# A change to a kernel

A Trainium2 kernel in raw Bass. Each change is traced through the code before it is run; then its result is given, and at the end why.

## The inputs

The reference program's inputs, by name, type and shape:

~~~text
x: float32 [8, 1024, 1024]
ctx_512: float32 [8, 64, 256]
L0_xattn_Wq: float32 [1024, 1024]
L0_xattn_Wkv_expand: float32 [2048, 256]
L0_xattn_Wout: float32 [1024, 1024]
L0_ffn_weight: bfloat16 [1024, 1024]
~~~

## The kernel

This version passes the check below. Parts that the changes do not touch are left out, as marked.

~~~python
from contextlib import ExitStack
import concourse.bass as bass
from concourse import mybir
F32 = mybir.dt.float32
F16 = mybir.dt.float16
BF16 = mybir.dt.bfloat16
U32 = mybir.dt.uint32
ALU = mybir.AluOpType
ACT = mybir.ActivationFunctionType
AX = mybir.AxisListType
ROWS_MAX = bass.bass_isa.ReduceOp.max
P = 128
HD = 64
LN_EPS = 1e-5
E4M3_MAX = 448.0
AMAX_TO = 2.0 ** 13
M_SCALE = 2.0 ** -20
N_SCALE = 2.0 ** -14
XN_SCALE = 2.0 ** 10
# ... lines 20 to 25 stand in the diff
MASKED = -3.0e38
def xattn_ffn_kernel(nc, x, ctx, Wq, Wkv, Wout, Wffn, out):
    B, S, H = x.shape
    SK, L = ctx.shape[1:]
    NH = H // HD
    NP = NH // 2
    CT = H // P
    LT = L // P
    TB = S // P
    T = B * TB
    KEYS = B * SK
    HALF = 512
# ... lines 38 to 40 left out
    with ExitStack() as scope:
        def sb(name, shape, dt):
            return scope.enter_context(nc.sbuf_tensor(name, shape, dt))
        def sem(name):
            return scope.enter_context(nc.semaphore(name))
        x1_dram = nc.dram_tensor("x1_scratch", [T * P, H], F32, kind="Internal").ap()
        kv_dram = nc.dram_tensor("kv_scratch", [2, P, 2 * NP, KEYS], F16, kind="Internal").ap()
        wq_stack = sb("wq_stack", [P, NH, H], F16)
        wo_t = sb("wo_t", [P, 2, NP, H], F16)
        m_buf = sb("m_buf", [P, 2, CT, H], F16)
        n_buf = sb("n_buf", [P, 2, NP, H], F16)
# ... lines 52 to 54 left out
        w8_raw = sb("w8_raw", [P, CT, H], BF16)
        tile_space = sb("tile_space", [P, 13, H], F32)
        xa = [tile_space[:, i, :] for i in (0, 1)]
        xr = [tile_space[:, i, :] for i in (2, 3)]
        xn = xa
        x1 = [tile_space[:, i, :] for i in (6, 7)]
        dev = xr
        sub = tile_space[:, 9, :]
# ... lines 63 to 69 left out
        xt_buf = [halves(i) for i in (5, 8)]
        pt_buf = [halves(i) for i in (10, 11)]
        xt_blocks = [blocks(i) for i in (5, 8)]
        pt_blocks = [blocks(i) for i in (10, 11)]
        ident = sb("ident", [P, P], F32)
        ident_bf = sb("ident_bf", [P, P], BF16)
# ... lines 76 to 80 left out
        to_f16 = sb("to_f16", [P, 4], F32)
        from_f16 = sb("from_f16", [P, 4], F32)
        score_scale = sb("score_scale", [P, 1], F32)
        out_scale = sb("out_scale", [P, 1], F32)
        small = sb("small", [P, 16], F32)
        stats_a = sb("stats_a", [P, 2, 6], F32)
        stats_b = sb("stats_b", [P, 2, 6], F32)
        mv_a = [sb(f"mv_a{i}", [P, 2], F32) for i in (0, 1)]
        mv_b = sb("mv_b", [P, 2], F32)
        veps = [sb(f"veps_x{i}", [P, 1], F32) for i in (0, 1)]
# ... lines 91 to 96 stand in the diff
        mean1 = sb("mean1", [P, T], F32)
# ... lines 98 to 105 stand in the diff
        ps_x = scope.enter_context(nc.psum_tensor("ps_x", [P, H], F32))
        ps_p = scope.enter_context(nc.psum_tensor("ps_p", [P, H], F32))
        def flat(t):
            return t[:].rearrange("p a b c -> p (a b c)")
        wq_f = flat(m_buf).bitcast(F32).rearrange("p (j c) -> p j c", c=H)
        wout_f = flat(n_buf).bitcast(F32).rearrange("p (a c) -> p a c", c=H)
        wkv_f = tile_space[:, 8:12, :].rearrange("p a (b l) -> p (a b) l", l=L)
        ctx_f = tile_space[:, 12, :].rearrange("p (a l) -> p a l", l=L)
        wkv_t = tile_space[:, 4:8, :].rearrange("p (a q) r -> p a (q r)", a=LT)
        ctx_t = tile_space[:, 3, :].rearrange("p (a k) -> p a k", a=LT)
# ... lines 116 to 154 left out
        got_xr = [sem("got_xr0"), sem("got_xr1")]
# ... lines 156 to 162 left out
        p_lo = sem("p_lo")
# ... lines 164 to 166 left out
        grow_free = [sem("grow_free0"), sem("grow_free1")]
        s_full = sem("s_full")
# ... lines 169 to 171 left out
        o_full = sem("o_full")
        x1_ready = sem("x1_ready")
        a_stats = sem("a_stats")
        a_aggr = sem("a_aggr")
        b_stats = sem("b_stats")
        b_aggr = sem("b_aggr")
# ... lines 178 to 181 left out
        kept = sem("kept")
        mean_ready = sem("mean_ready")
        dev_ready = sem("dev_ready")
        x1_done = sem("x1_done")
        x1_stored = [sem("x1_stored0"), sem("x1_stored1")]
# ... lines 187 to 198 stand in the diff
        quant_ready = sem("quant_ready")
        g_done = sem("g_done")
        a_done = sem("a_done")
        got_x1 = [sem(f"got_x1_{i}") for i in range(8)]
# ... lines 203 to 205 left out
        r_ready = sem("r_ready")
        r_full = sem("r_full")
        rt_ready = sem("rt_ready")
        y_full = sem("y_full")
# ... lines 210 to 218 stand in the diff
        x2 = [tile_space[:, i, :] for i in range(X2)]
        flat_n = flat(n_buf)
        v_t, u_t, g_t, a_t = ([flat_n[:, i * 2048:(i + 1) * 2048].bitcast(F32) for i in (k, k + 1)] for k in (0, 2, 4, 6))
        r_t = [tile_space[:, 10, :].bitcast(BF16)[:, i * H:(i + 1) * H] for i in (0, 1)]
        rt_t = [tile_space[:, 11, :].bitcast(BF16)[:, i * H:(i + 1) * H] for i in (0, 1)]
        y_t = [tile_space[:, 12, :].bitcast(BF16)[:, i * H:(i + 1) * H] for i in (0, 1)]
        r_ps = [ps_x[:, 0:HALF].bitcast(BF16), ps_p[:, 0:HALF].bitcast(BF16)]
        y_ps = [ps_s, ps_o]
        slots0 = [ps_s, ps_o, ps_x, ps_p]
        USES0 = 13
        def is_step(tt, n):
# ... lines 230 to 235 stand in the diff
        block = scope.enter_context(nc.Block())
        def batch(eng, b, step, unroll=False):
            step(b, 0, 0, b * TB)
            if unroll:
                for tt in range(1, 5):
                    step(b, tt, tt % 2, b * TB + tt)
            else:
                with eng.Fori(0, 2) as j:
                    step(b, 2 * j + 1, 1, b * TB + 2 * j + 1)
                    step(b, 2 * j + 2, 0, b * TB + 2 * j + 2)
            for tt in range(5, TB):
                step(b, tt, tt % 2, b * TB + tt)
        @block.sync
        def _(sp):
# ... lines 250 to 262 left out
            for i in range(2):
                half = slice(4 * i, 4 * i + 4)
                sp.dma_start(wout_f[:, half, :], wout_rows[:, half, :]).then_inc(got_wout[i], 16)
            def load_x(to, got, t, e):
                sp.dma_start(to[e], x_rows[bass.ds(t * P, P), :]).then_inc(got[e], 16)
# ... lines 268 to 311 left out
            sp.wait_ge(p_lo, 1)
            turn_p(0, 0)
            sp.dma_start(w8_raw[:], Wffn.rearrange("(a p) c -> p a c", p=P)).then_inc(got_w8, 16)
            def next_k(b):
                sp.wait_ge(grow_full[1], uses(b - 1, 0, CT - 1) + 1)
# ... lines 317 to 319 left out
            def next_v(b):
                sp.wait_ge(grow_full[1], uses(b - 1, 1, CT - 1) + 1)
                load_v(lambda s, rows: kv_dram[s, rows, NP:NG, bass.ds(b * SK, SK)])
            def step(b, tt, e, t):
                known = isinstance(t, int)
                if not (known and t == 0):
                    sp.wait_ge(x1_ready, t + 1)
                    sp.dma_start(x1_dram[bass.ds((t - 1) * P, P), :], x1[1 - e]).then_inc(x1_stored[1 - e], 16)
                if is_step(tt, 0) and not (known and t >= T - TB):
                    next_k(b + 1)
                if is_step(tt, 5) and not (known and t >= T - TB):
                    next_v(b + 1)
                if not known or t + 2 < T:
                    sp.wait_ge(x_lo, t + 3)
                    if not known or t + 4 < T:
                        load_x(xa, got_xa, t + 4, e)
                    turn_x(t + 2, e)
                if not known or t + 1 < T:
# ... lines 338 to 347 stand in the diff
                sp.dma_start(x2[i], x1_dram[bass.ds(t * P, P), :]).then_inc(got_x1[i], 16)
            for t in range(2):
                load_x1(t, t)
            for e in range(2):
                sp.wait_ge(x1_stored[e], 16 * (T // 2))
            sp.wait_ge(x1_done, T)
# ... lines 354 to 371 left out
        def _(pool):
            nc.gpsimd.memset(ident[:], 0.0).then_inc(const_made, 1)
# ... lines 374 to 381 left out
            nc.gpsimd.tensor_copy(ident_bf[:], ident[:]).then_inc(const_made, 1)
            nc.gpsimd.memset(flat(v_diag), 0.0).then_inc(diag_zeroed, 1)
            for i in range(2):
                pool.wait_ge(amax_rows, i + 1)
                nc.gpsimd.partition_all_reduce(amax4_all[:, i:i + 1], amax4[:, i:i + 1], P, ROWS_MAX).then_inc(amax_done, 1)
            def inverse_deviation(t, e):
                pool.wait_ge(var_ready, t + 1)
# ... lines 389 to 400 stand in the diff
            pool.wait_ge(var1_ready, 1)
# ... lines 402 to 409 stand in the diff
                    nc.gpsimd.tensor_tensor(x2[i], x2[i], y_t[i % 2], ALU.add).then_inc(sum_ready, 1)
        @block.tensor
        def _(pe):
            use = [0]
# ... lines 414 to 421 left out
            to = next_slot()
            for lt in range(LT):
                for a in range(KEYS // P):
                    mm = nc.tensor.transpose(to[:, (lt * 4 + a) * P:(lt * 4 + a + 1) * P],
                                             ctx_f[:, a, lt * P:(lt + 1) * P], ident[:])
            mm.then_inc(turned, 1)
            def turn_wkv(q):
                pe.wait_ge(got_wkv[q], 16)
                to = next_slot()
                for lt in range(LT):
                    for a in range(4):
                        mm = nc.tensor.transpose(to[:, (lt * 4 + a) * P:(lt * 4 + a + 1) * P],
                                                 wkv_f[:, 4 * q + a, lt * P:(lt + 1) * P], ident[:])
                mm.then_inc(turned, 1)
            def expand(g2):
                to = next_slot()
                for half in range(2):
                    g = 2 * g2 + half
                    for lt in range(LT):
                        mm = nc.tensor.matmul(to[:, half * HALF:(half + 1) * HALF],
                                              wkv_t[:, lt, g * P:(g + 1) * P], ctx_t[:, lt, :],
                                              start=(lt == 0), stop=(lt == LT - 1))
                mm.then_inc(turned, 1)
# ... lines 445 to 450 left out
            def make_m(ct, n):
                to = grow_ps[ct % 2]
                if not is_step(n, 0):
                    pe.wait_ge(grow_free[ct % 2], n)
                for h in range(NH):
                    cols = to[:, h * SK:(h + 1) * SK]
                    w = wq_stack[:, h, ct * P:(ct + 1) * P]
                    nc.tensor.matmul(cols, w, k_hilo[:, h, :], start=True, stop=False)
                    mm = nc.tensor.matmul(cols, w, k_lohi[:, h, :], start=False, stop=True)
                mm.then_inc(grow_full[ct % 2], 1)
            def make_n(j, n):
                to = grow_ps[j % 2]
                pe.wait_ge(grow_free[j % 2], n)
                for i, (vs, ws) in enumerate(PASSES):
                    for half in range(2):
                        cols = slice(half * HALF, (half + 1) * HALF)
# ... lines 467 to 474 stand in the diff
                            mm = nc.tensor.matmul(to[:, cols], left[:, ls, c * P:(c + 1) * P], right[:, rs, c, cols],
                                                  start=(c == 0 and i == 0),
                                                  stop=(c == CT - 1 and i == len(PASSES) - 1))
                    if c == CT - 1:
                        mm.then_inc(full, 1)
                    weave(c + 1)
            def turn(to, tile, full, by=ident):
                for c in range(CT):
                    mm = nc.tensor.transpose(to[:, c * P:(c + 1) * P], tile[:, c * P:(c + 1) * P], by[:])
                mm.then_inc(full, 1)
            def turn_w8(a):
# ... lines 486 to 492 stand in the diff
                n_here = is_step(tt, 0)
                if n_here:
# ... lines 495 to 526 stand in the diff
                to = (ps_s, ps_o)[j % 2]
                for a in range(CT):
                    mm = nc.tensor.transpose(to[:, a * P:(a + 1) * P], wout_f[:, a, j * P:(j + 1) * P], ident[:])
                mm.then_inc(wt_full, 1)
            pe.wait_ge(turned_read, USES0)
# ... lines 532 to 537 left out
            for c in range(CT):
                make_m(c, c // 2)
                if c == 1:
                    pe.wait_ge(wout_sum, CT)
                if c >= 1:
                    turn_wout(c)
            pe.wait_ge(wt_free, NP - 1)
            for k in range(2):
# ... lines 546 to 554 stand in the diff
                if not first:
                    pe.wait_ge(rt_ready, t - 1)
                turn(r_ps[e], r_t[e], r_full, ident_bf)
            def linear(t, e, first, between=lambda: None):
                pe.wait_ge(rt_ready, t + 1)
                if not first:
                    pe.wait_ge(y_ready, t - 1)
                for c in range(CT):
                    for half in range(2):
                        cols = slice(half * HALF, (half + 1) * HALF)
                        mm = nc.tensor.matmul(y_ps[e][:, cols], rt_t[e][:, c * P:(c + 1) * P], w8_t[:, c, cols],
                                              start=(c == 0), stop=(c == CT - 1))
# ... lines 567 to 572 stand in the diff
            linear(0, 0, True, lambda: turn_r(1, 1, True))
            turn_r(2, 0, False)
            linear(1, 1, True)
            with pe.Fori(1, T // 2 - 1) as j:
                turn_r(2 * j + 1, 1, False)
# ... lines 578 to 584 left out
        def _(act):
            def copy_out(n, to):
                act.wait_ge(turned, n + 1)
                nc.scalar.activation(to, slots0[n % 4][:].rearrange("p (a k) -> p a k", a=2),
                                     ACT.Copy).then_inc(turned_read, 1)
            def split_wq_hi(i):
                pairs = slice(2 * i, 2 * i + 2)
                nc.scalar.activation(wq_nat_hi[:, pairs, :], wq_f[:, pairs, :], ACT.Copy,
                                     scale=to_f16[:, 0:1]).then_inc(wq_hi, 1)
# ... lines 594 to 610 left out
            for i in range(2):
                part = slice(4 * i, 4 * i + 4)
                nc.scalar.activation(k_hi_t[:, part, :], k_f[:, part, :], ACT.Copy, scale=to_f16[:, 1:2]).then_inc(k_hi, 1)
# ... lines 614 to 623 left out
            def take_n(c, n):
                act.wait_ge(grow_full[c % 2], n + 1)
                nc.scalar.activation(n_buf[:, 0, c, :], grow_ps[c % 2][:], ACT.Copy,
                                     scale=N_SCALE).then_inc(grow_hi[c % 2], 1)
            def take_m(c, n):
                act.wait_ge(grow_full[c % 2], n + 1)
                nc.scalar.activation(m_buf[:, 0, c, :], grow_ps[c % 2][:], ACT.Copy,
                                     scale=M_SCALE).then_inc(grow_hi[c % 2], 1)
            def x_high(t, e):
# ... lines 633 to 635 left out
                nc.scalar.activation(x_rows2[:, 0, :], xn[e], ACT.Copy, scale=XN_SCALE).then_inc(x_hi, 1)
            def p_high(t):
                act.wait_ge(p_ready, t + 1)
                if not is_step(t, 0):
                    act.wait_ge(p_turned, 16 * t)
                nc.scalar.activation(p_rows2[:, 0, :], pr, ACT.Copy, scale=P_SCALE).then_inc(p_hi, 1)
            def exponentials(t):
                act.wait_ge(s_read, t + 1)
                nc.scalar.activation(ex, sub, ACT.Exp, scale=score_scale[:]).then_inc(exp_done, 1)
# ... lines 645 to 656 stand in the diff
                                     ACT.Copy).then_inc(w8_read, 1)
            def step(b, tt, e, t):
                known = isinstance(t, int)
                last = known and t >= T - TB
                grow_n = lambda c: take_n(c, uses(b, 1, c))
                if is_step(tt, 0):
                    if known and t == 0:
                        act.wait_ge(kv_stored, 64)
                    for c in range(2):
                        grow_n(c)
                if not (known and t == 0):
                    deviations(t - 1, 1 - e)
# ... lines 669 to 678 stand in the diff
                if last and tt >= 1:
                    copy_w8(tt - 1)
                if not known or t + 1 < T:
                    exponentials(t + 1)
                grow = is_step(tt, TB - 2) and not last
                grow_m = lambda c: take_m(c, uses(b + 1, 0, c))
                if grow:
                    grow_m(0)
                    grow_m(1)
                if not known or t + 1 < T:
                    p_high(t + 1)
                if grow:
                    for c in range(2, CT):
                        grow_m(c)
            def take_wout(j):
                act.wait_ge(wt_full, j + 1)
                nc.scalar.activation(wo_t[:, 0, j, :], (ps_s, ps_o)[j % 2][:], ACT.Copy,
                                     scale=to_f16[:, 2:3]).then_inc(wt_hi, 1)
            act.wait_ge(scales_made, 3)
            for c in range(CT):
# ... lines 699 to 701 left out
                take_wout(c)
                if c == 4:
                    x_high(0, 0)
            x_high(1, 1)
# ... lines 706 to 717 stand in the diff
                    act.wait_ge(g_done, t - 1)
                nc.scalar.activation(u_t[e], x2[i], ACT.Identity, bias=quant_b20[:, bass.ds(t, 1)],
                                     scale=quant_a20[:, bass.ds(t, 1)]).then_inc(u_ready, 1)
                if e == 0 and not is_step(t, 0):
                    if not first:
                        act.wait_ge(a_done, t - 1)
                    nc.scalar.activation(v_t[e], x2[i], ACT.Identity, bias=quant_b[:, bass.ds(t, 1)],
                                         scale=quant_a[:, bass.ds(t, 1)]).then_inc(v_ready, 1)
            def copy_rt(t, e, first):
# ... lines 727 to 729 left out
                nc.scalar.activation(rt_t[e], r_ps[e], ACT.Copy).then_inc(rt_ready, 1)
            def scaled(t, e, first):
# ... lines 732 to 734 left out
                nc.scalar.activation(y_t[e], y_ps[e][:], ACT.Copy, scale=small[:, 8:9]).then_inc(y_ready, 1)
# ... lines 736 to 756 left out
        def _(dve):
            steps = [0]
            def then(ins):
                steps[0] += 1
                ins.then_inc(dve_step, 1)
                dve.wait_ge(dve_step, steps[0])
            def powers(cols, n):
# ... lines 764 to 768 left out
                nc.vector.reciprocal(to_f16[:, cols], from_f16[:, cols]).then_inc(scales_made, 1)
                dve.wait_ge(scales_made, n)
            for i in range(4):
                dve.wait_ge(got_wq[i], 16)
                nc.vector.tensor_reduce(small[:, 4 + i:5 + i], wq_f[:, 2 * i:2 * i + 2, :], AX.XY, ALU.max,
                                        apply_absolute_value=True).then_inc(dve_step, 1)
# ... lines 775 to 816 left out
            def p_low(t):
                dve.wait_ge(p_hi, t + 1)
                nc.vector.scalar_tensor_tensor(out=p_rows2[:, 1, :], in0=pr, scalar=P_SCALE, in1=p_rows2[:, 0, :],
                                               op0=ALU.mult, op1=ALU.subtract).then_inc(p_lo, 1)
            def variance(t, e):
                dve.wait_ge(got_xa[e], (t - e) * 8 + 16)
                for half in range(2):
                    nc.vector.bn_stats(stats_a[:, half, :], xa[e][:, half * HALF:(half + 1) * HALF]).then_inc(a_stats, 1)
                dve.wait_ge(a_stats, 2 * t + 2)
                nc.vector.memset(wait_carrier[:], 0.0)
                nc.vector.bn_aggr(mv_a[e][:], stats_a[:].rearrange("p a b -> p (a b)")).then_inc(a_aggr, 1)
                dve.wait_ge(a_aggr, t + 1)
                nc.vector.tensor_scalar(veps[e][:], mv_a[e][:, 1:2], LN_EPS, None, ALU.add).then_inc(var_ready, 1)
            def normalise(t, e):
                dve.wait_ge(rstd_ready, t + 1)
                nc.vector.tensor_scalar(xn[e], xa[e], mv_a[e][:, 0:1], rstd[e][:], ALU.subtract,
                                        ALU.mult).then_inc(xn_ready, 1)
# ... lines 834 to 837 left out
            def mask_scores(t):
                dve.wait_ge(s_full, t + 1)
                nc.vector.tensor_tensor(heads(ps_s[:]), heads(ps_s[:]),
                                        causal[:].unsqueeze(1).to_broadcast([P, NH, SK]), ALU.add).then_inc(masked, 1)
            def maxima(t, masks=None):
                if masks is None:
                    dve.wait_ge(s_full, t + 1)
                else:
                    dve.wait_ge(masked, masks)
                nc.vector.tensor_reduce(hmax[:], heads(ps_s[:]), AX.X, ALU.max).then_inc(max_done, 1)
                dve.wait_ge(max_done, t + 1)
                nc.vector.tensor_tensor(heads(sub), heads(ps_s[:]), across(hmax[:]), ALU.subtract).then_inc(s_read, 1)
            def sums(t):
                dve.wait_ge(exp_done, t + 1)
                nc.vector.tensor_reduce(hsum[:], heads(ex), AX.X, ALU.add).then_inc(sum_done, 1)
            def probabilities(t):
# ... lines 854 to 856 left out
                nc.vector.tensor_tensor(heads(pr), heads(ex), across(hinv[:]), ALU.mult).then_inc(p_ready, 1)
            def residual(t, e, stored=True):
                dve.wait_ge(o_full, t + 1)
                dve.wait_ge(got_xr[e], (t - e) * 8 + 16)
                if stored:
                    dve.wait_ge(x1_stored[e], (t - e) * 8)
                nc.vector.scalar_tensor_tensor(out=x1[e], in0=ps_o[:], scalar=out_scale[:], in1=xr[e], op0=ALU.mult,
                                               op1=ALU.add).then_inc(x1_ready, 1)
            def statistics(t, e):
                dve.wait_ge(x1_ready, t + 2)
                for half in range(2):
                    nc.vector.bn_stats(stats_b[:, half, :], x1[e][:, half * HALF:(half + 1) * HALF]).then_inc(b_stats, 1)
                dve.wait_ge(b_stats, 2 * t + 2)
                nc.vector.memset(wait_carrier[:], 0.0)
                nc.vector.bn_aggr(mv_b[:], stats_b[:].rearrange("p a b -> p (a b)")).then_inc(b_aggr, 1)
                dve.wait_ge(b_aggr, t + 1)
                nc.vector.tensor_scalar(neg_mean[e][:], mv_b[:, 0:1], -1.0, None, ALU.mult).then_inc(mean_ready, 1)
                nc.vector.tensor_copy(mean1[:, bass.ds(t, 1)], mv_b[:, 0:1]).then_inc(kept, 1)
                nc.vector.tensor_scalar(var1[:, bass.ds(t, 1)], mv_b[:, 1:2], LN_EPS, None, ALU.add).then_inc(kept, 1)
# ... lines 876 to 898 stand in the diff
                ahead = not known or t + 2 < T
                here = is_step(tt, 0)
                grow_n = lambda c: take_n(c, uses(b, 1, c))
                grow_m = lambda c: take_m(c, uses(b + 1, 0, c))
                if not (known and t == 0):
                    residual(t - 1, 1 - e, stored=not (known and t < 3))
                if here:
                    grow_n(0)
                if not (known and t == 0):
# ... lines 908 to 914 left out
                if not (known and t == 0):
                    peak(t - 1, 1 - e)
                if ahead:
                    normalise(t + 2, e)
                if here:
                    grow_n(3)
                if ahead:
                    x_low(t + 2, e)
# ... lines 923 to 930 stand in the diff
                        maxima(t + 1, masks=b + 2)
                    else:
                        maxima(t + 1)
                    sums(t + 1)
                grow = is_step(tt, TB - 2) and not last
                if grow:
                    grow_m(0)
                if not known or t + 1 < T:
                    probabilities(t + 1)
                if grow:
                    grow_m(1)
                if not known or t + 1 < T:
                    p_low(t + 1)
# ... lines 944 to 963 stand in the diff
                                               in1=wo_t[:, 0, j, :], op0=ALU.mult, op1=ALU.subtract).then_inc(wt_free, 1)
            dve.wait_ge(wout_sum, CT)
            nc.vector.tensor_reduce(amax4[:, 2:3], wout_sums[:], AX.X, ALU.add).then_inc(amax_rows, 1)
            powers(slice(2, 4), 3)
            then(nc.vector.tensor_scalar(out_scale[:], from_f16[:, 2:3], from_f16[:, 3:4],
                                         1.0 / (N_SCALE * P_SCALE), ALU.mult, ALU.mult))
            for c in range(CT):
# ... lines 971 to 982 left out
            nc.vector.scalar_tensor_tensor(out=v_lo_t, in0=v_f, scalar=to_f16[:, 3:4], in1=v_hi_t, op0=ALU.mult,
                                           op1=ALU.subtract).then_inc(v_split, 1)
            dve.wait_ge(kv_stored, 32)
            mask_scores(0)
            maxima(0, masks=1)
            sums(0)
# ... lines 989 to 1008 stand in the diff
            then(nc.vector.scalar_tensor_tensor(out=quant_b[:], in0=mean1[:], scalar=-1.0, in1=quant_a[:], op0=ALU.mult,
                                                op1=ALU.mult))
            nc.vector.tensor_scalar(small[:, 8:9], small[:, 6:7], small[:, 4:5], None, ALU.mult).then_inc(dve_step, 1)
            nc.vector.tensor_scalar(quant_a20, quant_a[:], ROUND_SHIFT, None, ALU.mult).then_inc(dve_step, 1)
            steps[0] += 2
            dve.wait_ge(dve_step, steps[0])
            nc.vector.tensor_scalar(quant_b20, quant_b[:], ROUND_SHIFT, None, ALU.mult).then_inc(quant_ready, 1)
            def constant_g(t, e, first=False):
# ... lines 1017 to 1019 left out
                nc.vector.tensor_scalar(g_t[e].bitcast(U32), u_t[e].bitcast(U32), EXPONENT_BITS, HALF_BIT,
                                        ALU.bitwise_and, ALU.bitwise_or).then_inc(g_done, 1)
            def value_v(t, i, first=False):
# ... lines 1023 to 1025 left out
                nc.vector.tensor_scalar(v_t[1], x2[i], quant_a[:, bass.ds(t, 1)], quant_b[:, bass.ds(t, 1)], ALU.mult,
                                        ALU.add).then_inc(v_odd, 1)
            def rounded(t, e, first=False):
# ... lines 1029 to 1031 left out
                nc.vector.scalar_tensor_tensor(out=r_t[e], in0=g_t[e], scalar=ROUND_LEAST, in1=a_t[e], op0=ALU.max,
                                               op1=ALU.subtract).then_inc(r_ready, 1)
            def two_tiles(base, i, before, last=False):
# ... lines 1035 to 1038 left out
                nc.vector.scalar_tensor_tensor(out=a_t[0], in0=g_t[0], scalar=ROUND_LEAST, in1=v_t[0], op0=ALU.max,
                                               op1=ALU.add).then_inc(a_done, 1)
# ... lines 1041 to 1048 left out
                nc.vector.scalar_tensor_tensor(out=a_t[1], in0=g_t[1], scalar=ROUND_LEAST, in1=v_t[1], op0=ALU.max,
                                               op1=ALU.add).then_inc(a_done, 1)
# ... lines 1051 to 1054 left out
            nc.vector.tensor_scalar(v_t[0], x2[0], quant_a[:, 0:1], quant_b[:, 0:1], ALU.mult, ALU.add).then_inc(v_ready, 1)
# ... lines 1056 to 1082 left out
~~~

## The check

Each version is built for the chip and then run in the instruction-level simulator with its race detector on. The run must end, and the outputs must be finite and agree with the reference within bounds. A version can fail by a data race, a semaphore race, a deadlock, NaN or inf, wrong values, a read of memory that it has not written, or a refusal by the build. The simulator fills memory that was never written with NaN and refuses most reads of bytes that still belong to an earlier tile.

## Change 1, to the kernel above

~~~diff
--- before.py
+++ after.py
@@ -20,6 +20,7 @@
 P_SCALE = 2.0 ** 14
 AMAX_FLOOR = 2.0 ** -40
 ROUND_SHIFT = 2.0 ** 20
+ROUND_UNDER = 2.0 ** 20 - 4.0
 ROUND_LEAST = 1.5 * 2.0 ** 14
 EXPONENT_BITS = 0x7F800000
 HALF_BIT = 0x00400000
@@ -91,6 +92,7 @@
         rstd = [sb(f"rstd_x{i}", [P, 1], F32) for i in (0, 1)]
         neg_mean = [sb(f"neg_mean{i}", [P, 1], F32) for i in (0, 1)]
         wait_carrier = sb("wait_carrier", [P, 1], F32)
+        w_amax = sb("w_amax", [P, CT], F32)
         hmax = sb("hmax", [P, NH], F32)
         hsum = sb("hsum", [P, NH], F32)
         hinv = sb("hinv", [P, NH], F32)
@@ -98,8 +100,10 @@
         var1 = sb("var1", [P, T], F32)
         rstd1 = sb("rstd1", [P, T], F32)
         peak1 = sb("peak1", [P, T], F32)
-        quant_a = sb("quant_a", [P, T], F32)
-        quant_b = sb("quant_b", [P, T], F32)
+        quant_ab = sb("quant_ab", [P, 2 * T], F32)
+        quant_a, quant_b = quant_ab[:, 0:T], quant_ab[:, T:2 * T]
+        w_spread = quant_ab[:, 0:P]
+        spread = tile_space[:, 9, 0:P]
         quant_a20, quant_b20 = ident[:, 0:T], ident[:, T:2 * T]
         ps_s = scope.enter_context(nc.psum_tensor("ps_s", [P, H], F32))
         ps_o = scope.enter_context(nc.psum_tensor("ps_o", [P, H], F32))
@@ -187,12 +191,17 @@
         var1_ready = sem("var1_ready")
         rstd1_ready = sem("rstd1_ready")
         got_w8 = sem("got_w8")
+        w_amax_part = sem("w_amax_part")
         w_amax_rows = sem("w_amax_rows")
-        w_amax_done = sem("w_amax_done")
+        w_amax_turned = sem("w_amax_turned")
         w_scale_made = sem("w_scale_made")
         w_quot = sem("w_quot")
+        w_value = sem("w_value")
+        w_magnitude = sem("w_magnitude")
         x_amax_rows = sem("x_amax_rows")
-        x_amax_done = sem("x_amax_done")
+        x_amax_turned = sem("x_amax_turned")
+        o_half = sem("o_half")
+        end_step = sem("end_step")
         w8_ready = sem("w8_ready")
         w8_full = sem("w8_full")
         w8_read = sem("w8_read")
@@ -210,9 +219,6 @@
         y_ready = sem("y_ready")
         sum_ready = sem("sum_ready")
         out_stored = [sem(f"out_stored{i}") for i in range(8)]
-        wq_flat = wq_stack[:].rearrange("p h c -> p (h c)")
-        w_tmp = [wq_flat[:, i * 2048:(i + 1) * 2048].bitcast(F32) for i in range(4)]
-        w8_q = [wq_flat[:, 8192 + i * H:8192 + (i + 1) * H].bitcast(BF16) for i in range(2)]
         w8_t = wo_t[:, 0].bitcast(BF16)
         w8_ps = [ps_p[:, 0:HALF].bitcast(BF16), ps_x[:, 0:HALF].bitcast(BF16)]
         X2 = 8
@@ -230,6 +236,8 @@
             return isinstance(tt, int) and tt == n
         QUAD = CT // 2
         grow_ps = [ps_p, ps_x]
+        AMAX_AT = {(0, 5): (0, 1), (0, 7): (2, 3), (1, 5): (4, 5), (1, 7): (6, 7)}
+        QUANT_AT = {(3 + a // 2, 2 + a % 2 * 2): a for a in range(CT)}
         def uses(b, grown, c):
             return b * CT + grown * QUAD + c // 2
         PASSES = ((0, 0), (0, 1), (1, 0))
@@ -338,10 +346,8 @@
                     sp.wait_ge(p_lo, t + 2)
                     load_x(xr, got_xr, t + 1, 1 - e)
                     turn_p(t + 1, 1 - e)
-            batch(sp, 0, step)
-            with sp.Fori(1, B - 1) as b:
-                batch(sp, b, step)
-            batch(sp, B - 1, step, unroll=True)
+            for b in range(B):
+                batch(sp, b, step, unroll=(b == B - 1))
             sp.wait_ge(x1_ready, T + 1)
             sp.dma_start(x1_dram[(T - 1) * P:T * P, :], x1[(T - 1) % 2]).then_inc(x1_stored[(T - 1) % 2], 16)
             def load_x1(t, i):
@@ -389,12 +395,7 @@
                 nc.gpsimd.tensor_tensor(rstd[e][:], veps[e][:], minus_half[:, 0:1], ALU.pow).then_inc(rstd_ready, 1)
             pool.wait_ge(amax_rows, 3)
             nc.gpsimd.partition_all_reduce(amax4_all[:, 2:4], amax4[:, 2:4], P, ROWS_MAX).then_inc(amax_done, 1)
-            with pool.Fori(0, TB // 2) as j:
-                inverse_deviation(2 * j, 0)
-                inverse_deviation(2 * j + 1, 1)
-            pool.wait_ge(w_amax_rows, 1)
-            nc.gpsimd.partition_all_reduce(small[:, 1:2], small[:, 0:1], P, ROWS_MAX).then_inc(w_amax_done, 1)
-            with pool.Fori(TB // 2, T // 2) as j:
+            with pool.Fori(0, T // 2) as j:
                 inverse_deviation(2 * j, 0)
                 inverse_deviation(2 * j + 1, 1)
             old, new = slice(0, T - TB), slice(T - TB, T)
@@ -402,8 +403,6 @@
             nc.gpsimd.tensor_tensor(rstd1[:, old], var1[:, old], minus_half[:, old], ALU.pow).then_inc(rstd1_ready, 1)
             pool.wait_ge(var1_ready, 2)
             nc.gpsimd.tensor_tensor(rstd1[:, new], var1[:, new], minus_half[:, new], ALU.pow).then_inc(rstd1_ready, 1)
-            pool.wait_ge(x_amax_rows, 1)
-            nc.gpsimd.partition_all_reduce(small[:, 3:4], small[:, 2:3], P, ROWS_MAX).then_inc(x_amax_done, 1)
             with pool.Fori(0, T // X2) as q:
                 for i in range(X2):
                     pool.wait_ge(y_ready, q * X2 + i + 1)
@@ -467,8 +466,9 @@
                         mm = nc.tensor.matmul(to[:, cols], v_diag[:, vs, j, :], wo_t[:, ws, j, cols],
                                               start=(i == 0), stop=(i == len(PASSES) - 1))
                 mm.then_inc(grow_full[j % 2], 1)
-            def split_product(to, left, right, full, weave=lambda c: None):
+            def split_product(to, left, right, full, weave=lambda c: None, ready=lambda c: None):
                 for c in range(CT):
+                    ready(c)
                     for i, (ls, rs) in enumerate(PASSES):
                         for half in range(2):
                             cols = slice(half * HALF, (half + 1) * HALF)
@@ -486,7 +486,7 @@
                 pe.wait_ge(w8_ready, a + 1)
                 if a >= 2:
                     pe.wait_ge(w8_read, a - 1)
-                turn(w8_ps[a % 2], w8_q[a % 2], w8_full, ident_bf)
+                turn(w8_ps[a % 2], w8_raw[:, a, :], w8_full, ident_bf)
             def step(b, tt, e, t):
                 known = isinstance(t, int)
                 last = known and t >= T - TB
@@ -495,32 +495,46 @@
                     pe.wait_ge(got_v, 64 * b + 64)
                 if not known or t + 1 < T:
                     m_last = is_step(tt, TB - 1)
-                    if m_last:
-                        for k in range(2):
-                            pe.wait_ge(grow_free[k], uses(b + 1, 0, CT - 2) + (k == 0))
                     pe.wait_ge(x_turned, 16 * t + 32)
                     pe.wait_ge(s_read, t + 1)
                     def between(c):
                         if n_here and c < CT:
                             make_n(c, uses(b, 1, c))
-                        if m_last and c == CT - 1:
-                            pe.wait_ge(grow_free[1], uses(b + 1, 0, CT - 1) + 1)
+                    def m_chunk(c):
+                        if m_last:
+                            pe.wait_ge(grow_free[c % 2], uses(b + 1, 0, c) + 1)
                     between(0)
-                    split_product(ps_s, xt_buf[1 - e], m_buf, s_full, between)
+                    split_product(ps_s, xt_buf[1 - e], m_buf, s_full, between, m_chunk)
                 if last and tt >= 1:
                     turn_w8(tt - 1)
-                if n_here:
-                    for k in range(2):
-                        pe.wait_ge(grow_free[k], uses(b, 1, CT - 1) + 1)
+                if b == 2 and is_step(tt, 5):
+                    pe.wait_ge(w_amax_rows, 1)
+                    nc.tensor.transpose(ps_x[:, 0:P], w_spread, ident[:]).then_inc(w_amax_turned, 1)
                 pe.wait_ge(p_turned, 16 * t + 16)
                 pe.wait_ge(x1_ready, t + 1)
                 if is_step(tt, TB - 2) and not last:
                     pe.wait_ge(got_k, 128 * b + 256)
+                    if b == 2:
+                        pe.wait_ge(w_scale_made, 1)
+                    if b >= 3:
+                        pe.wait_ge(w8_ready, 2 * (b - 2))
                     def next_m(c):
                         make_m(c - 1, uses(b + 1, 0, c - 1))
                     split_product(ps_o, pt_buf[e], n_buf, o_full, next_m)
+                elif known and t == T - 1:
+                    for half in range(2):
+                        cols = slice(half * HALF, (half + 1) * HALF)
+                        for c in range(CT):
+                            for i, (ls, rs) in enumerate(PASSES):
+                                mm = nc.tensor.matmul(ps_o[:, cols], pt_buf[e][:, ls, c * P:(c + 1) * P],
+                                                      n_buf[:, rs, c, cols], start=(c == 0 and i == 0),
+                                                      stop=(c == CT - 1 and i == len(PASSES) - 1))
+                        mm.then_inc((o_half, o_full)[half], 1)
                 else:
-                    split_product(ps_o, pt_buf[e], n_buf, o_full)
+                    def n_chunk(c):
+                        if n_here:
+                            pe.wait_ge(grow_free[c % 2], uses(b, 1, c) + 1)
+                    split_product(ps_o, pt_buf[e], n_buf, o_full, ready=n_chunk)
             def turn_wout(j):
                 if j >= 2:
                     pe.wait_ge(wt_free, j - 1)
@@ -546,9 +560,8 @@
                 pe.wait_ge(grow_free[k], QUAD)
             pe.wait_ge(x_turned, 16)
             split_product(ps_s, xt_buf[0], m_buf, s_full)
-            with pe.Fori(0, B - 1) as b:
-                batch(pe, b, step)
-            batch(pe, B - 1, step, unroll=True)
+            for b in range(B):
+                batch(pe, b, step, unroll=(b == B - 1))
             turn_w8(CT - 1)
             def turn_r(t, e, first):
                 pe.wait_ge(r_ready, t + 1)
@@ -567,6 +580,8 @@
                     if c == CT // 2:
                         between()
                 mm.then_inc(y_full, 1)
+            pe.wait_ge(x_amax_rows, 1)
+            nc.tensor.transpose(ps_x[:, 0:P], spread, ident[:]).then_inc(x_amax_turned, 1)
             pe.wait_ge(w8_read, CT)
             pe.wait_ge(x1_ready, T + 1)
             turn_r(0, 0, True)
@@ -645,12 +660,15 @@
             def deviations(t, e):
                 act.wait_ge(mean_ready, t + 1)
                 nc.scalar.activation(dev[e], x1[e], ACT.Abs, bias=neg_mean[e][:]).then_inc(dev_ready, 1)
-            def quotients(a):
-                if a == 0:
-                    act.wait_ge(w_scale_made, 1)
-                else:
+            def quotients(a, b):
+                act.wait_ge(w_scale_made, 1)
+                act.wait_ge(grow_free[0], uses(b, 1, CT - 2) + 1)
+                if a > 0:
                     act.wait_ge(w8_ready, a)
-                nc.scalar.activation(w_tmp[0], w8_raw[:, a, :], ACT.Copy, scale=small[:, 5:6]).then_inc(w_quot, 1)
+                nc.scalar.activation(ps_p[:], w8_raw[:, a, :], ACT.Copy, scale=small[:, 5:6]).then_inc(w_quot, 1)
+            def w_magnitudes(a):
+                act.wait_ge(w_value, a + 1)
+                nc.scalar.activation(ps_x[:], ps_p[:], ACT.Abs, scale=ROUND_UNDER).then_inc(w_magnitude, 1)
             def copy_w8(a):
                 act.wait_ge(w8_full, a + 1)
                 nc.scalar.activation(w8_t[:, :, a * P:(a + 1) * P], w8_ps[a % 2].rearrange("p (c o) -> p c o", c=CT),
@@ -669,10 +687,13 @@
                 if is_step(tt, 0):
                     for c in range(2, 4):
                         grow_n(c)
-                if last:
-                    quotients(tt)
+                piece = QUANT_AT.get((b, tt))
+                if piece is not None:
+                    quotients(piece, b)
                 if not known or t + 2 < T:
                     x_high(t + 2, e)
+                if piece is not None:
+                    w_magnitudes(piece)
                 if is_step(tt, 0):
                     for c in range(4, CT):
                         grow_n(c)
@@ -706,12 +727,9 @@
             nc.scalar.activation(v_hi_t, v_f, ACT.Copy, scale=to_f16[:, 3:4]).then_inc(v_hi, 1)
             exponentials(0)
             p_high(0)
-            batch(act, 0, step)
-            with act.Fori(1, B - 1) as b:
-                batch(act, b, step)
-            batch(act, B - 1, step, unroll=True)
+            for b in range(B):
+                batch(act, b, step, unroll=True)
             copy_w8(CT - 1)
-            deviations(T - 1, 1)
             def values(t, i, e, first):
                 act.wait_ge(got_x1[i], (t - i) * (16 // X2) + 16)
                 if not first:
@@ -876,23 +894,19 @@
             def peak(t, e):
                 dve.wait_ge(dev_ready, t + 1)
                 nc.vector.tensor_reduce(peak1[:, bass.ds(t, 1)], dev[e], AX.X, ALU.max).then_inc(x1_done, 1)
-            def round_e4m3(rounded, v, u, g, s):
-                then(nc.vector.tensor_scalar(g.bitcast(U32), u.bitcast(U32), EXPONENT_BITS, HALF_BIT,
-                                             ALU.bitwise_and, ALU.bitwise_or))
-                then(nc.vector.scalar_tensor_tensor(out=s, in0=g, scalar=ROUND_LEAST, in1=v, op0=ALU.max, op1=ALU.add))
-                return nc.vector.scalar_tensor_tensor(out=rounded, in0=g, scalar=ROUND_LEAST, in1=s, op0=ALU.max,
-                                                      op1=ALU.subtract)
-            def quantise_w8(a):
+            def w_values(a):
                 SPLIT16 = 2.0 ** 8 + 1.0
-                w, s, v, u = w_tmp
                 dve.wait_ge(w_quot, a + 1)
-                then(nc.vector.scalar_tensor_tensor(out=s, in0=w, scalar=SPLIT16, in1=w, op0=ALU.mult, op1=ALU.subtract))
-                then(nc.vector.scalar_tensor_tensor(out=v, in0=w, scalar=SPLIT16, in1=s, op0=ALU.mult, op1=ALU.subtract))
-                then(nc.vector.tensor_scalar(u, v, ROUND_SHIFT, None, ALU.mult))
-                if a >= 2:
-                    dve.wait_ge(w8_full, a - 1)
-                round_e4m3(w8_q[a % 2], v, u, w, s).then_inc(w8_ready, 1)
-                dve.wait_ge(w8_ready, a + 1)
+                then(nc.vector.scalar_tensor_tensor(out=ps_x[:], in0=ps_p[:], scalar=SPLIT16, in1=ps_p[:], op0=ALU.mult,
+                                                    op1=ALU.subtract))
+                nc.vector.scalar_tensor_tensor(out=ps_p[:], in0=ps_p[:], scalar=SPLIT16, in1=ps_x[:], op0=ALU.mult,
+                                               op1=ALU.subtract).then_inc(w_value, 1)
+            def w_rounded(a):
+                dve.wait_ge(w_magnitude, a + 1)
+                then(nc.vector.scalar_tensor_tensor(out=ps_p[:], in0=ps_x[:], scalar=ROUND_LEAST, in1=ps_p[:],
+                                                    op0=ALU.max, op1=ALU.add))
+                nc.vector.scalar_tensor_tensor(out=w8_raw[:, a, :], in0=ps_x[:], scalar=ROUND_LEAST, in1=ps_p[:],
+                                               op0=ALU.max, op1=ALU.subtract).then_inc(w8_ready, 1)
             def step(b, tt, e, t):
                 known = isinstance(t, int)
                 last = known and t >= T - TB
@@ -923,8 +937,9 @@
                 if here:
                     for c in range(4, CT):
                         grow_n(c)
-                if last and tt < TB - 1:
-                    quantise_w8(tt)
+                piece = QUANT_AT.get((b, tt))
+                if piece is not None:
+                    w_values(piece)
                 if not known or t + 1 < T:
                     if is_step(tt, TB - 1):
                         mask_scores(t + 1)
@@ -944,20 +959,25 @@
                 if grow:
                     for c in range(2, CT):
                         grow_m(c)
-                if known and t == 3:
+                if piece is not None:
+                    w_rounded(piece)
+                for a in AMAX_AT.get((b, tt), ()):
                     dve.wait_ge(got_w8, 16)
-                    nc.vector.tensor_reduce(small[:, 0:1], w8_raw[:], AX.XY, ALU.max,
-                                            apply_absolute_value=True).then_inc(w_amax_rows, 1)
-                if known and t == 6:
-                    dve.wait_ge(w_amax_done, 1)
+                    nc.vector.tensor_reduce(w_amax[:, a:a + 1], w8_raw[:, a, :], AX.X, ALU.max,
+                                            apply_absolute_value=True).then_inc(w_amax_part, 1)
+                if (b, tt) == (2, 0):
+                    dve.wait_ge(w_amax_part, CT)
+                    then(nc.vector.tensor_reduce(small[:, 0:1], w_amax[:], AX.X, ALU.max))
+                    nc.vector.tensor_copy(w_spread, small[:, 0:1].to_broadcast([P, P])).then_inc(w_amax_rows, 1)
+                if (b, tt) == (2, 5):
+                    dve.wait_ge(w_amax_turned, 1)
+                    then(nc.vector.tensor_reduce(small[:, 1:2], ps_x[:, 0:P], AX.X, ALU.max))
                     then(nc.vector.tensor_scalar(small[:, 4:5], small[:, 1:2], 1.0 / E4M3_MAX, 1e-12, ALU.mult, ALU.max))
                     nc.vector.reciprocal(small[:, 5:6], small[:, 4:5]).then_inc(w_scale_made, 1)
                 if last:
                     if tt == 1:
                         dve.wait_ge(kept, 2 * (T - TB))
                         nc.vector.tensor_copy(small[:, 15:16], mv_b[:, 0:1]).then_inc(var1_ready, 1)
-                    if tt == TB - 1:
-                        quantise_w8(tt)
             def take_wout(j):
                 dve.wait_ge(wt_hi, j + 1)
                 nc.vector.scalar_tensor_tensor(out=wo_t[:, 1, j, :], in0=(ps_s, ps_o)[j % 2][:], scalar=to_f16[:, 2:3],
@@ -989,20 +1009,44 @@
             probabilities(0)
             p_low(0)
             nc.vector.memset(wait_carrier[:], 0.0).then_inc(x1_ready, 1)
-            batch(dve, 0, step, unroll=True)
-            with dve.Fori(1, B - 1) as b:
-                batch(dve, b, step)
-            batch(dve, B - 1, step, unroll=True)
-            residual(T - 1, 1)
-            statistics(T - 1, 1)
-            dve.wait_ge(kept, 2 * T)
-            nc.vector.tensor_copy(small[:, 15:16], mv_b[:, 0:1]).then_inc(var1_ready, 1)
-            peak(T - 1, 1)
+            for b in range(B):
+                batch(dve, b, step, unroll=True)
+            edge = small[:, 8:12]
+            dve.wait_ge(got_xr[1], (T - 2) * 8 + 16)
+            dve.wait_ge(x1_stored[1], (T - 2) * 8)
+            for half in range(2):
+                cols = slice(half * HALF, (half + 1) * HALF)
+                dve.wait_ge((o_half, o_full)[half], (1, T)[half])
+                nc.vector.scalar_tensor_tensor(out=x1[1][:, cols], in0=ps_o[:, cols], scalar=out_scale[:],
+                                               in1=xr[1][:, cols], op0=ALU.mult,
+                                               op1=ALU.add).then_inc((end_step, x1_ready)[half], 1)
+                dve.wait_ge((end_step, x1_ready)[half], (1, T + 1)[half])
+                nc.vector.bn_stats(stats_b[:, half, :], x1[1][:, cols]).then_inc(b_stats, 1)
+                for k, what in enumerate((ALU.max, ALU.min)):
+                    nc.vector.tensor_reduce(edge[:, 2 * k + half:2 * k + half + 1], x1[1][:, cols], AX.X,
+                                            what).then_inc(end_step, 1)
+            dve.wait_ge(b_stats, 2 * T)
+            nc.vector.memset(wait_carrier[:], 0.0)
+            nc.vector.bn_aggr(mv_b[:], stats_b[:].rearrange("p a b -> p (a b)")).then_inc(b_aggr, 1)
+            dve.wait_ge(b_aggr, T)
+            nc.vector.tensor_scalar(var1[:, T - 1:T], mv_b[:, 1:2], LN_EPS, None, ALU.add).then_inc(var1_ready, 1)
+            nc.vector.tensor_copy(mean1[:, T - 1:T], mv_b[:, 0:1]).then_inc(kept, 1)
+            dve.wait_ge(end_step, 5)
+            nc.vector.tensor_tensor(edge[:, 0:1], edge[:, 0:1], edge[:, 1:2], ALU.max).then_inc(end_step, 1)
+            nc.vector.tensor_tensor(edge[:, 2:3], edge[:, 2:3], edge[:, 3:4], ALU.min).then_inc(end_step, 1)
+            dve.wait_ge(end_step, 7)
+            nc.vector.tensor_tensor(edge[:, 0:1], edge[:, 0:1], mv_b[:, 0:1], ALU.subtract).then_inc(end_step, 1)
+            nc.vector.tensor_tensor(edge[:, 2:3], mv_b[:, 0:1], edge[:, 2:3], ALU.subtract).then_inc(end_step, 1)
+            dve.wait_ge(end_step, 9)
+            nc.vector.tensor_tensor(peak1[:, T - 1:T], edge[:, 0:1], edge[:, 2:3], ALU.max).then_inc(x1_done, 1)
             dve.wait_ge(rstd1_ready, 2)
             dve.wait_ge(x1_done, T)
-            then(nc.vector.tensor_tensor(quant_a20, peak1[:], rstd1[:], ALU.mult))
-            nc.vector.tensor_reduce(small[:, 2:3], quant_a20, AX.X, ALU.max).then_inc(x_amax_rows, 1)
-            dve.wait_ge(x_amax_done, 1)
+            then(nc.vector.tensor_tensor(quant_a[:], peak1[:], rstd1[:], ALU.mult))
+            then(nc.vector.tensor_reduce(small[:, 2:3], quant_a[:], AX.X, ALU.max))
+            nc.vector.tensor_copy(spread, small[:, 2:3].to_broadcast([P, P])).then_inc(x_amax_rows, 1)
+            dve.wait_ge(x_amax_turned, 1)
+            then(nc.vector.tensor_reduce(small[:, 3:4], ps_x[:, 0:P], AX.X, ALU.max))
+            dve.wait_ge(kept, 2 * T - 1)
             then(nc.vector.tensor_scalar(small[:, 6:7], small[:, 3:4], 1.0 / E4M3_MAX, 1e-12, ALU.mult, ALU.max))
             then(nc.vector.reciprocal(small[:, 7:8], small[:, 6:7]))
             then(nc.vector.tensor_scalar(quant_a[:], rstd1[:], small[:, 7:8], None, ALU.mult))
~~~

### Trace

1. The diff, hunk by hunk.
 - Constants: adds ROUND_UNDER.
 - Buffers: adds `w_amax`. quant_a and quant_b become halves of `quant_ab`. `w_spread` aliases it, and `spread` aliases slot 9 of tile_space.
 - Semaphores: w_amax_done and x_amax_done go. Part, turned, value, magnitude, o_half and end_step arrive.
 - w_tmp and w8_q go. AMAX_AT and QUANT_AT arrive.
 - SP: Python loop over b.
 - Pool: two all-reduces removed.
 - PE: transposes w8_raw, waits chunk by chunk, transposes w_spread and spread into ps_x, and computes the last product by halves.
 - ACT: quotients and magnitudes go into ps_p/ps_x, all batches are unrolled, and `deviations(T - 1, 1)` is removed.
 - DVE: the weight rounding runs in PSUM, and the end of the last tile is rewritten with edge and end_step.

2. Sizes. `copy_w8(tt - 1)` with a final `copy_w8(CT - 1)` gives TB = CT = 8. KEYS // P is 4 by the `lt * 4 + a` indexing, and NH*SK fills H = 1024 with NH = 16, so SK = 64, B = 8, T = 64. `quant_ab` has 128 columns, so `quant_ab[:, 0:P]` fits exactly. The new SBUF is 32 bytes per partition, so space is not in question.

3. Lookups by (b, tt). On ACT and DVE every batch is now unrolled, so `QUANT_AT.get((b, tt))` sees integers. PE keeps Fori for tt 1 to 4 in batches 0 to 6, but tests only tt 0, 5, 6 and 7, which are known there. No piece is skipped: a = 0..7 falls at b = 3..6, tt = 2 and 4.

4. Weight maximum. AMAX parts come in batch 0 at tt 5 and 7 and batch 1 at tt 5 and 7, eight increments, matching `dve.wait_ge(w_amax_part, CT)` at (2, 0). PE at (2, 5) waits `w_amax_rows`. ps_x was released by `n_chunk` at tt 0, which reaches grow_free[1] ≥ uses(2,1,7)+1. The next make_m into ps_x follows `pe.wait_ge(w_scale_made, 1)`. This closes.

5. Is ps_p free when quotients writes it? Piece 0 at (3, 2) waits grow_free[0] ≥ uses(3,1,6)+1, so the DVE reads of N chunk 6 are done. Piece 1 also waits `w8_ready` ≥ 1. PE at tt 6 waits `w8_ready, 2 * (b - 2)`: b = 3 needs 2, b = 6 needs 8. make_m cannot overrun a piece.

6. Rounding without the exponent mask. g = |v|·(2^20 − 4) has ulp 2^(e−3) for |v| above a power of two, and g + v stays under the next binade. At a tie, q = k + 1/2 makes 4q even and q·2^20 even, so ties go to even. The method itself is sound.

7. Are the operands legal? `scalar_tensor_tensor(out=ps_x[:], in0=ps_p[:], ..., in1=ps_p[:])` and `in0=ps_x[:], ..., in1=ps_p[:]` each take two tensor inputs from PSUM. The Trainium skill's PSUM page allows a VectorE instruction one; with two the chip reads the second as zeros and reports no error. On the chip the split would give s = 257w and a wrong quantised weight. No printed line shows whether the build refuses or the simulator models it. This is a real fault, whose visible form is a refusal or wrong values.

8. Last product. PE fills ps_o columns 0 to 511, increments `o_half`, then fills columns 512 to 1023 and increments `o_full`. The halves are different banks, so DVE may read the first while PE writes the second. o_full reaches T = 64.

9. DVE end counts. end_step: half-0 residual 1, its two reduces 3, half 1's two reduces 5, then 7 and 9; waits are 1, 5, 7, 9. b_stats reaches 128 = 2T. kept: 63 statistics × 2 = 126, plus one = 127 = `2 * T - 1`. x1_done: 63 peaks plus one = 64. All close. Before the second `var1_ready` the former wait on `kept` is gone, so earlier var1 columns rest on DVE queue order; this stays a smaller doubt.

10. Does the final transpose damage ident? `quant_a20` aliases ident, but its first write now follows `dve.wait_ge(x_amax_turned, 1)`, so PE has finished with ident. `spread` uses slot 9, outside x2 (slots 0 to 7); its last use as sub was read before exp_done, which sums(63) waits for.

11. Who still uses ps_x when `spread` is transposed into it? `w8_ps[1]` is `ps_x[:, 0:HALF]`, so `turn_w8(7)` writes that bank and ACT's `copy_w8(7)` reads it after `act.wait_ge(w8_full, a + 1)`, that is 8. PE then does `pe.wait_ge(x_amax_rows, 1)` and `nc.tensor.transpose(ps_x[:, 0:P], spread, ident[:])`. `pe.wait_ge(w8_read, CT)` stands after that transpose. turn_w8(7) itself waited only w8_read ≥ 6.

12. Could x_amax_rows imply copy_w8(7) through DVE? It needs o_full 64, rstd1_ready 2 from Pool and x1_done 64.
 - Pool waits `var1_ready` from DVE for it, and nothing from ACT before it.
 - DVE's last wait on ACT's tile work is `dev_ready` ≥ 63 in peak(62), from deviations(62) in ACT step 63, which precedes copy_w8(6) and copy_w8(7).
 - The removed `deviations(T - 1, 1)` stood directly after `copy_w8(CT - 1)` on ACT, and peak(63) waited for it. That path is gone.
 - The new final peak comes from edge on DVE alone.

13. Does PE queue order help? It orders turn_w8(7) before the new transpose, not ACT's read between them. So ACT's read of ps_x columns 0 to 511 and PE's write of columns 0 to 127 of the same bank have no ordering edge. The skill's PSUM page says TensorE write against ScalarE read in one bank and quadrant collides. Usual timing may keep them apart, but no semaphore does.

14. Deadlock: the DVE chain to x_amax_rows needs nothing from PE after o_full, and PE's w8_ready ≥ 8 was met in batch 6. No cycle appears.

15. Weighing. The unordered pair on ps_x (step 11) follows from printed lines on every schedule, and the race detector should meet it during the run, before outputs are compared. The two-PSUM operands come next: wrong values if the zero read is modelled, or an earlier refusal if the build checks it. The forecast is a data race between copy_w8(7) and the transpose of `spread`.

Verdict before the run: it fails with a data race (chance of passing: 10 in 100).

### Result

The version was refused by the build.

~~~text
AssertionError: scalar_tensor_tensor: in0 and in1 cannot both be in PSUM; an instruction reads at most one non-scalar input from PSUM (copy one to SBUF first)
  line 1013, in _: batch(dve, b, step, unroll=True)
  line 249, in batch: step(b, tt, tt % 2, b * TB + tt)
  line 942, in step: w_values(piece)
  line 900, in w_values: then(nc.vector.scalar_tensor_tensor(out=ps_x[:], in0=ps_p[:], scalar=SPLIT16, in1=ps_p[:], op0=ALU.mult,
~~~

## Trying a fix

Step 7 found it: line 900, from 942 and 1013, gives `in0=ps_p[:]` and `in1=ps_p[:]`; `w_rounded` repeats it. Each needs an SBUF operand; `sub` is free then and costs no space. The patch also closes step 11's race and step 9's `kept` doubt.

~~~diff
--- before.py
+++ after.py
@@ -581,7 +581,7 @@
                         between()
                 mm.then_inc(y_full, 1)
+            pe.wait_ge(w8_read, CT)
             pe.wait_ge(x_amax_rows, 1)
             nc.tensor.transpose(ps_x[:, 0:P], spread, ident[:]).then_inc(x_amax_turned, 1)
-            pe.wait_ge(w8_read, CT)
             pe.wait_ge(x1_ready, T + 1)
             turn_r(0, 0, True)
@@ -661,10 +661,11 @@
                 act.wait_ge(mean_ready, t + 1)
                 nc.scalar.activation(dev[e], x1[e], ACT.Abs, bias=neg_mean[e][:]).then_inc(dev_ready, 1)
-            def quotients(a, b):
+            def quotients(a, b, t):
                 act.wait_ge(w_scale_made, 1)
+                act.wait_ge(p_lo, t + 1)
                 act.wait_ge(grow_free[0], uses(b, 1, CT - 2) + 1)
                 if a > 0:
                     act.wait_ge(w8_ready, a)
-                nc.scalar.activation(ps_p[:], w8_raw[:, a, :], ACT.Copy, scale=small[:, 5:6]).then_inc(w_quot, 1)
+                nc.scalar.activation(sub, w8_raw[:, a, :], ACT.Copy, scale=small[:, 5:6]).then_inc(w_quot, 1)
             def w_magnitudes(a):
                 act.wait_ge(w_value, a + 1)
@@ -690,5 +691,5 @@
                 piece = QUANT_AT.get((b, tt))
                 if piece is not None:
-                    quotients(piece, b)
+                    quotients(piece, b, t)
                 if not known or t + 2 < T:
                     x_high(t + 2, e)
@@ -898,13 +899,15 @@
                 SPLIT16 = 2.0 ** 8 + 1.0
                 dve.wait_ge(w_quot, a + 1)
-                then(nc.vector.scalar_tensor_tensor(out=ps_x[:], in0=ps_p[:], scalar=SPLIT16, in1=ps_p[:], op0=ALU.mult,
+                then(nc.vector.scalar_tensor_tensor(out=ps_x[:], in0=sub, scalar=SPLIT16, in1=sub, op0=ALU.mult,
                                                     op1=ALU.subtract))
-                nc.vector.scalar_tensor_tensor(out=ps_p[:], in0=ps_p[:], scalar=SPLIT16, in1=ps_x[:], op0=ALU.mult,
+                nc.vector.scalar_tensor_tensor(out=ps_p[:], in0=sub, scalar=SPLIT16, in1=ps_x[:], op0=ALU.mult,
                                                op1=ALU.subtract).then_inc(w_value, 1)
-            def w_rounded(a):
+            def w_rounded(a, t):
                 dve.wait_ge(w_magnitude, a + 1)
-                then(nc.vector.scalar_tensor_tensor(out=ps_p[:], in0=ps_x[:], scalar=ROUND_LEAST, in1=ps_p[:],
+                dve.wait_ge(p_lo, t + 2)
+                then(nc.vector.tensor_copy(sub, ps_p[:]))
+                then(nc.vector.scalar_tensor_tensor(out=sub, in0=ps_x[:], scalar=ROUND_LEAST, in1=sub,
                                                     op0=ALU.max, op1=ALU.add))
-                nc.vector.scalar_tensor_tensor(out=w8_raw[:, a, :], in0=ps_x[:], scalar=ROUND_LEAST, in1=ps_p[:],
+                nc.vector.scalar_tensor_tensor(out=w8_raw[:, a, :], in0=ps_x[:], scalar=ROUND_LEAST, in1=sub,
                                                op0=ALU.max, op1=ALU.subtract).then_inc(w8_ready, 1)
             def step(b, tt, e, t):
@@ -961,5 +964,5 @@
                         grow_m(c)
                 if piece is not None:
-                    w_rounded(piece)
+                    w_rounded(piece, t)
                 for a in AMAX_AT.get((b, tt), ()):
                     dve.wait_ge(got_w8, 16)
@@ -1030,4 +1033,5 @@
             nc.vector.bn_aggr(mv_b[:], stats_b[:].rearrange("p a b -> p (a b)")).then_inc(b_aggr, 1)
             dve.wait_ge(b_aggr, T)
+            dve.wait_ge(kept, 2 * (T - 1))
             nc.vector.tensor_scalar(var1[:, T - 1:T], mv_b[:, 1:2], LN_EPS, None, ALU.add).then_inc(var1_ready, 1)
             nc.vector.tensor_copy(mean1[:, T - 1:T], mv_b[:, 0:1]).then_inc(kept, 1)
~~~

Each patched instruction reads at most one PSUM tensor. `sub` is used only between one tile's `p_low` and the next `maxima`, its start guarded by `p_lo`; ACT's new wait closes no cycle. The final transpose now follows all eight `w8_read` counts, and `kept` reaches 126 before its new wait. Risk remains in the left-out aliases of slot 9 and in faults the build refusal hid, such as an unordered PSUM access elsewhere in the change. Chance of passing: 72 in 100.

The patched version passed the check.

The run confirms that the operands were the fault: the patched version builds and passes; it was not run on a chip. The patch cures the fault and keeps only part of the rounding in PSUM: `sub` holds the quotients, a copy of the split values and the sums, with one `tensor_copy` more per piece. That `sub` is free then partly guesses at the left-out definitions of `ex` and `pr`. No run tested the moved `w8_read` wait or the `kept` wait alone, so neither is proven.

## Why change 1 failed

The deciding rule is the builder's: a VectorE instruction reads at most one non-scalar input from PSUM. The Trainium skill's PSUM page states the same limit for the chip. Before the change, `quantise_w8` kept its operands in `w_tmp`, views of the SBUF tensor `wq_stack`. All four instructions of `w_values` and `w_rounded` broke the rule; the second of `w_values` did so with `in0=ps_p[:]` and `in1=ps_x[:]`.

On a chip. The build refuses this version, so no program exists and nothing reaches a chip.

The trace in hindsight. Step 7 left open whether the build enforces the limit. Step 15 then ranked its finding below a race that can only appear in a run. A refusal comes before any run, and the check lists one, so step 7 should have decided the forecast. The printed passing lines also kept to the limit: `residual` pairs `in0=ps_o[:]` with SBUF `in1=xr[e]`, and `mask_scores` pairs `ps_s` with `causal`.

The race of steps 11 to 13 stands by the printed lines: nothing orders `copy_w8(7)`, reading `ps_x`, before the transpose of `spread` into that bank. No run showed it. The patched version does not have it, because `pe.wait_ge(w8_read, CT)` now stands before that transpose.

The counts in steps 3, 5 and 9 hold when recounted.

To carry over. When a change moves VectorE temporaries from SBUF into PSUM, check every two-tensor instruction for both inputs in PSUM. Rank an operand the build can refuse above any race that needs a run.
